# A change to a kernel

A Trainium2 kernel in raw Bass. Each change is traced through the code before it is run; then its result is given, and at the end why.

## The inputs

The reference program's inputs, by name, type and shape:

~~~text
L0_attn_x: float32 [16, 512, 128]
L0_attn_Wq: float32 [1024, 128]
L0_attn_Wk: float32 [256, 128]
L0_attn_Wv: float32 [256, 128]
L0_attn_Wo: float32 [128, 1024]
L0_attn_qA: float32 [8, 128]
L0_attn_qB: float32 [1024, 8]
L0_attn_kA: float32 [8, 128]
L0_attn_kB: float32 [256, 8]
L0_attn_vA: float32 [8, 128]
L0_attn_vB: float32 [256, 8]
L0_attn_oA: float32 [8, 1024]
L0_attn_oB: float32 [128, 8]
L0_ffn_router_w: float32 [128, 64]
L0_ffn_router_b: float32 [64]
L0_ffn_w1: float32 [64, 128, 32]
L0_ffn_b1: float32 [64, 32]
L0_ffn_w2: float32 [64, 32, 128]
L0_ffn_b2: float32 [64, 128]
L0_ffn_sw1: float32 [2, 128, 256]
L0_ffn_sb1: float32 [2, 256]
L0_ffn_sw2: float32 [2, 256, 128]
L0_ffn_sb2: float32 [2, 128]
~~~

## The kernel

This version passes the check below. Parts that the changes do not touch are left out, as marked.

~~~python
from contextlib import ExitStack
import concourse.bass as bass
from concourse import mybir
F32 = mybir.dt.float32
F32R = mybir.dt.float32r
ALU = mybir.AluOpType
ACT = mybir.ActivationFunctionType
AX_X = mybir.AxisListType.X
P = 128
NQ, NKV, HD, RANK = 16, 4, 64, 8
HALF = HD // 2
NE, EH, TOPK = 64, 32, 8
ES, HS = 2, 256
EPS = 1e-5
LORA_SCALE = 16 / RANK
QK_SCALE = HD ** -0.5
class Batch:
    def __init__(self, const, reg=None):
        self.const, self.reg = const, reg
        self.parity = const % 2
    def plus(self, n):
        return Batch(self.const + n, self.reg)
    def index(self):
        return self.const if self.reg is None else self.reg * 2 + self.const
    def nth(self, per_batch, k):
        base = self.const * per_batch + k
        return base if self.reg is None else self.reg * (2 * per_batch) + base
    def has(self, per_batch, k):
        return self.const * per_batch + k > 0
def layer_program(nc, ctx, args, x1_dram, out):
    (x, Wq, Wk, Wv, Wo, qA, qB, kA, kB, vA, vB, oA, oB, router_w, router_b,
     w1, b1, w2, b2, sw1, sb1, sw2, sb2, cos_t, sin_t, ident_d, sel_d, sel_m_d, one_hot_d, low_rows_d, spread_d) = args
    NB, S, D = x.shape
    TT = S // P
    PAIRS = NQ // 2
    GP = PAIRS // NKV
    PERIODS = PAIRS * TT // 2
    AHEAD = 5
    ALL = NB * PERIODS
    QKV = (NQ + 2 * NKV) * HD
    OCH = QKV // P
    PROJ = TT * (QKV // 512)
    EC = NE * EH // P
    EPC = P // EH
    SC = ES * HS // P
    CHUNKS = EC + SC
    LEAD = 4
    RING = LEAD + 1
    assert D == P and S == 512 and NB % 2 == 0 and NB >= 4 and CHUNKS % RING == 0
    assert (2 * (NB - 1)) % 3 == 0 and PERIODS == 16
    def sb(name, shape, dt=F32):
        return ctx.enter_context(nc.sbuf_tensor(name, shape, dt))
    def psum(name):
        return ctx.enter_context(nc.psum_tensor(name, [P, 512], F32))
    def sem(name):
        return ctx.enter_context(nc.semaphore(name))
    def next_tensor():
        return (nc.sbuf_base + 31) // 32 * 32
# ... lines 59 to 69 left out
    wqkv_hi = sb("wqkv_hi", [P, QKV], F32R)
    wqkv_lo = sb("wqkv_lo", [P, QKV], F32R)
    at_work = next_tensor()
    xt_hi = sb("xt_hi", [P, S], F32R)
    xt_lo = sb("xt_lo", [P, S], F32R)
# ... lines 75 to 82 left out
    O_RING = PAIRS + 2
    o_t = sb("o_t", [P, O_RING, S])
    wo_hi = sb("wo_hi", [P, PAIRS, D], F32R)
    wo_lo = sb("wo_lo", [P, PAIRS, D], F32R)
    o_hi = sb("o_hi", [P, 2, S], F32R)
    o_lo = sb("o_lo", [P, 2, S], F32R)
# ... lines 89 to 108 left out
    def over(start, *tensors):
        placed = []
        for name, shape, dt in tensors:
            placed.append(nc.alloc_sbuf_tensor_at(name, shape, dt, offset=start))
            size = 4
            for n in shape[1:]:
                size *= n
            start += size
        return placed
# ... lines 118 to 178 left out
    ps_pair = [ctx.enter_context(nc.psum_tensor(f"ps_pair{i}", [P, 2, 512], F32)) for i in range(2)]
    ps_out = psum("ps_out")
    ps_prep = psum("ps_prep")
    ps_post = psum("ps_post")
# ... lines 183 to 199 left out
    max_done = sem("max_done")
    max_turned = sem("max_turned")
    max_ready = sem("max_ready")
    pv_done = sem("pv_done")
    add_done = sem("add_done")
    half_added = sem("half_added")
    sums_done = sem("sums_done")
    o_copied = sem("o_copied")
    x_loaded = sem("x_loaded")
    prep_pe = sem("prep_pe")
    prep_free = sem("prep_free")
    prep_dve = sem("prep_dve")
    prep_stat = sem("prep_stat")
    prep_rstd = sem("prep_rstd")
    prep_chain = sem("prep_chain")
    post_chain = sem("post_chain")
    xt_hi_done = sem("xt_hi_done")
    roped = sem("roped")
    rope_sum = sem("rope_sum")
    stacked_hi = sem("stacked_hi")
    stacked = sem("stacked")
    spread_done = sem("spread_done")
    y_turned = sem("y_turned")
    inv_done = sem("inv_done")
    inv_hi_done = sem("inv_hi_done")
    inv_lo_done = sem("inv_lo_done")
    scaled = sem("scaled")
    o_high = sem("o_high")
    o_low = sem("o_low")
    projected = sem("projected")
    y_copied = sem("y_copied")
    post_stat = sem("post_stat")
    post_rstd = sem("post_rstd")
    x_again_loaded = sem("x_again_loaded")
    post_dve = sem("post_dve")
    x1_done = sem("x1_done")
    x1_stored = sem("x1_stored")
    loaded_small = sem("loaded_small")
    loaded_w1 = sem("loaded_w1")
    loaded_w2 = sem("loaded_w2")
    loaded_spread = sem("loaded_spread")
    set_pe2 = sem("set_pe2")
    set_act2 = sem("set_act2")
    set_dve2 = sem("set_dve2")
    xe_loaded = sem("xe_loaded")
    norm_dve = sem("norm_dve")
    norm_stat = sem("norm_stat")
    norm_rstd = sem("norm_rstd")
    norm_chain = sem("norm_chain")
    ye_chain = sem("ye_chain")
    prep_pe2 = sem("prep_pe2")
    xe_copied = sem("xe_copied")
    split_dve = sem("split_dve")
    route_dve = sem("route_dve")
    route_exp = sem("route_exp")
    weight_ready = sem("weight_ready")
    up_done = sem("up_done")
    activated = sem("activated")
    weighted = sem("weighted")
    gated_hi_done = sem("gated_hi_done")
    gated_lo_done = sem("gated_lo_done")
# ... lines 261 to 269 left out
    def step(s):
        t = s // 2 % PERIODS
        return t // 2, 2 * (t % 2) + s % 2
    def q_of(b, pair, part):
        return q_block[(2 * b + pair // 4) % 3][:, part, pair % 4, :]
    def tile_and_columns(n):
        return (n, 2) if n < TT else ((n - TT) % TT, (n - TT) // TT)
    PROJ_AT = [r for r in range(PERIODS - 1) if r % 4 != 3]
    TURN_AT = [((r + 1, 3), (r + 2, 2), (r + 1, 3))[r % 4] for r in PROJ_AT[:-1]] + [(PERIODS, 3)]
    assert len(PROJ_AT) == PROJ
    first_jobs = [("x", 0), ("proj", 0)]
    for n in range(PROJ):
        if n + 1 < PROJ:
            first_jobs.append(("proj", n + 1))
        first_jobs.append(("turn", n))
    prep_jobs = {(4 * g - 2, 3): ("max", g, 0) for g in range(1, ALL // 4)}
    for c in range(1, NB):
        first = (c - 1) * PERIODS
        prep_jobs[first - 1, 3] = ("x", c, 0)
        for n in range(PROJ):
            prep_jobs[first + PROJ_AT[n], 1] = ("proj", c, n)
            prep_jobs[first + TURN_AT[n][0], TURN_AT[n][1]] = ("turn", c, n)
    prep_order = sorted(prep_jobs)
    assert len(prep_order) == ALL // 4 - 1 + (NB - 1) * (1 + 2 * PROJ)
    counted = [(0,) + job for job in first_jobs] + [(c, kind, n) for kind, c, n in (prep_jobs[at] for at in prep_order) if kind != "max"]
    position = {job: k for k, job in enumerate(counted)}
    def prepared(c, job):
        return position[(c,) + job] + 1
    def job_at(t, side):
        return prep_jobs.get((t, side), (None, 0, 0))
    def prep_bank(c, job):
        if c == 0 and job[0] == "proj":
            return half_bank[job[1] % 3]
        if c == 0 and job[0] == "turn":
            return (half_bank[3], ps_sum[:])[job[1] % 2]
        return ps_prep[:]
    X_STATS, X_NORM = 13, 14
    INV_HI = 1
    SPREAD = 2
    O_SPLIT = 5
    O_PROJ = 6
    Y_COPY, Y_NORMED = 14, 15
    def spread_at(r, side):
        pair = 2 * (r - SPREAD) + (side == 4)
        return pair if 0 <= pair < PAIRS else None
    def spread_bank(pair, alone):
        return half_bank[pair % 4] if alone else ps_post[:]
    def lora_of(o):
        return 0 if o < 8 else 1 if o < 10 else 2
    ROUTER_AT = {"stats": -8, "out": -6, "turn": -4, "split": -3, "logits": -2, "shift": -1, "exp": 0, "probs": 1,
                 "top": 2, "match": 3, "pick": 4, "weigh": 5, "low": 6, "turn_weights": 9, "copy": 10}
    ROUTER_FIRST = {"stats": 0, "out": 2, "turn": 4, "split": 5, "logits": 5, "shift": 6, "exp": 7, "probs": 8,
                    "top": 9, "match": 10, "pick": 11, "weigh": 12, "low": 13, "turn_weights": 14, "copy": 14}
    Y_TURN, Y_STATS, Y_NORM, Y_SUM = 2, 7, 9, 11
    ROUTE_PE = 3
    ROUTE = 11
    A_BIAS, A_BIAS_SPLIT, A_W1_SPLIT, A_SPREAD_COPY, A_W2_SPLIT = 1, 2, 3, 8, 9
    A_STATS, A_NORM, A_TURN, A_LOGITS, A_SHIFT, A_PICK, A_TURN_W = 10, 11, 12, 12, 13, 14, 15
    PIECES = CHUNKS * P // 512
    SET_DVE = 4 + 4 * PIECES
    x_tiles = x.rearrange("b (t p) d -> p (b t) d", p=P)
    x1_tiles = x1_dram.rearrange("b (t p) d -> p (b t) d", p=P)
    out_tiles = out.rearrange("b (t p) d -> p (b t) d", p=P)
    block = ctx.enter_context(nc.Block())
    def slots(slot):
        for n in range(NB):
            slot(Batch(n), left=NB - 1 - n, first=n == 0)
    def routed(b, c, stage):
        at = ROUTER_AT[stage]
        if b.const == 0 and c == ROUTER_FIRST[stage]:
            return Batch(1)
        if at < 0 and c == at + CHUNKS and b.const + 2 < NB:
            return b.plus(2)
        if at >= 0 and c == at and b.const > 0 and b.const + 1 < NB:
            return b.plus(1)
        return None
    @block.sync
    def _(sp):
# ... lines 348 to 366 left out
        def load_x(c):
            sp.wait_ge(prep_dve, c.nth(1, 0))
            sp.dma_start(x_in[:], x_tiles[:, bass.ds(c.index() * TT, TT), :]).then_inc(x_loaded, 16)
        def store_x1(a):
            sp.wait_ge(x1_done, a.nth(1, 1))
            sp.dma_start(x1_tiles[:, bass.ds(a.index() * TT, TT), :], x1).then_inc(x1_stored, 16)
        def load_x_again(a):
            if a.has(1, 0):
                sp.wait_ge(x1_done, a.nth(1, 0))
            sp.dma_start(x_again[:], x_tiles[:, bass.ds(a.index() * TT, TT), :]).then_inc(x_again_loaded, 16)
        def load_x1(c):
            sp.wait_ge(norm_dve, c.nth(1, 0))
            sp.dma_start(x_in[:], x1_tiles[:, bass.ds(c.index() * TT, TT), :]).then_inc(xe_loaded, 16)
        def load_again(a):
            if a.has(1, 0):
                sp.wait_ge(out_done, a.nth(1, 0))
            sp.dma_start(xe_again[:], x1_tiles[:, bass.ds(a.index() * TT, TT), :]).then_inc(xe_again_loaded, 16)
        def store(a):
            sp.wait_ge(out_done, a.nth(1, 1))
            sp.dma_start(out_tiles[:, bass.ds(a.index() * TT, TT), :], out_sb[:]).then_inc(out_stored, 16)
        def load_experts():
            sp.wait_ge(stacked, PROJ * NB)
            sp.dma_start(w1_sb[:, 0:EC * P].rearrange("d (e h) -> d e h", e=NE), w1.rearrange("e d h -> d e h")).then_inc(loaded_w1, 16)
            sp.dma_start(w1_sb[:, EC * P:CHUNKS * P].rearrange("d (e h) -> d e h", e=ES), sw1.rearrange("e d h -> d e h")).then_inc(loaded_w1, 16)
            sp.dma_start(w2_sb[:, 0:EC * D].rearrange("p (c d) -> p c d", d=D), w2.rearrange("(c e) h d -> (e h) c d", e=EPC)).then_inc(loaded_w2, 16)
            sp.dma_start(w2_sb[:, EC * D:CHUNKS * D].rearrange("p (c d) -> p c d", d=D), sw2.rearrange("e (c h) d -> h (e c) d", h=P)).then_inc(loaded_w2, 16)
        def load_spread():
            sp.wait_ge(pv_done, ALL - PERIODS)
            sp.dma_start(spread_raw[:], spread_d).then_inc(loaded_spread, 16)
        def load_first_x1():
            sp.wait_ge(x1_stored, 16)
            sp.wait_ge(set_dve2, 4 + 2 * PIECES)
            sp.dma_start(x_in[:], x1_tiles[:, 0:TT, :]).then_inc(xe_loaded, 16)
        def slot(b, left=0, first=False):
            if left >= 2:
                load_x(b.plus(2))
            if not left:
                load_experts()
                load_spread()
                load_first_x1()
            if not first:
                load_x_again(b.plus(-1))
                store_x1(b.plus(-1))
        def experts_slot(b, left=0, first=False):
            if left >= 2:
                load_x1(b.plus(2))
            if not first:
                load_again(b.plus(-1))
                store(b.plus(-1))
# ... lines 416 to 428 left out
    def _(pool):
# ... lines 430 to 432 left out
        def rstd_of(which, b, stat, done, chain, chain_value):
            pool.wait_ge(stat, b.nth(1, 1))
            nc.gpsimd.tensor_tensor(rstd[:, which, :], mean_var[:, which, :, 1], eps[:], ALU.add).then_inc(chain, 1)
            pool.wait_ge(chain, chain_value)
            nc.gpsimd.tensor_tensor(rstd[:, which, :], rstd[:, which, :], minus_half[:], ALU.pow).then_inc(done, 1)
# ... lines 438 to 450 left out
        def add_probs(t):
# ... lines 452 to 457 left out
            if t % 2 == 0:
                nc.gpsimd.tensor_tensor(total, probs[:, at, :, :], probs[:, at + 1, :, :], ALU.add).then_inc(add_done, 1)
            else:
                pool.wait_ge(exp_done, 2 * t + 1)
                pool.wait_ge(add_done, t)
                nc.gpsimd.tensor_tensor(total, total, probs[:, at, :, :], ALU.add).then_inc(half_added, 1)
                pool.wait_ge(exp_done, 2 * t + 2)
                pool.wait_ge(half_added, t // 2 + 1)
                nc.gpsimd.tensor_tensor(total, total, probs[:, at + 1, :, :], ALU.add).then_inc(add_done, 1)
        def out_low(a, pair):
            n = a * PAIRS + pair
            pool.wait_ge(o_high, n + 1)
            if n >= 2:
                pool.wait_ge(projected, n - 1)
            nc.gpsimd.tensor_tensor(o_lo[:, n % 2, :], o_t[:, n % O_RING, :], o_hi[:, n % 2, :].bitcast(F32),
                                    ALU.subtract).then_inc(o_low, 1)
        def gate_lo(b, c):
            pool.wait_ge(gated_hi_done, b.nth(CHUNKS, c + 1))
            if b.has(CHUNKS, c + 1 - RING):
                pool.wait_ge(down_done, b.nth(CHUNKS, c + 1 - RING))
            nc.gpsimd.tensor_tensor(gated_lo[:, c % RING, :], gated[:, c % RING, :], gated_hi[:, c % RING, :].bitcast(F32),
                                    ALU.subtract).then_inc(gated_lo_done, 1)
# ... lines 480 to 494 left out
        def experts_slot(b, left=0, first=False):
            for c in range(CHUNKS):
                if c + LEAD < CHUNKS:
                    gate_lo(b, c + LEAD)
                elif left:
                    gate_lo(b.plus(1), c + LEAD - CHUNKS)
                n = routed(b, c, "stats")
                if n:
                    rstd_of(2, n, norm_stat, norm_rstd, norm_chain, n.const + 1)
                if not first and c == Y_STATS:
                    rstd_of(3, b.plus(-1), post_stat2, post_rstd2, ye_chain, b.const)
# ... lines 506 to 512 left out
        for pair in range(PAIRS):
# ... lines 514 to 520 left out
    def _(act):
        def x_hi(c):
            act.wait_ge(prep_pe, prepared(c, ("x", 0)))
            nc.scalar.activation(xt_hi[:], ps_prep[:], ACT.Copy).then_inc(xt_hi_done, 1)
        def stack_hi(c, n):
            tt, col = tile_and_columns(n)
            cols = slice(tt * P, tt * P + P)
            act.wait_ge(prep_pe, prepared(c, ("turn", n)))
            bank = prep_bank(c, ("turn", n))
            if col < 2:
# ... lines 531 to 536 left out
            if c >= 2 and tt == 0:
                act.wait_ge(st_done, 2 * (c - 1) * PERIODS)
            nc.scalar.activation(k_pair[c % 2][:, :, 0, cols], bank.rearrange("p (h t) -> p h t", h=NKV), ACT.Copy).then_inc(stacked_hi, 1)
        def exp(s):
            act.wait_ge(st_done, s + 1)
            t = s // 2
            if s % 2 == 0 and t >= 2:
                act.wait_ge(pv_done, t - 1)
                act.wait_ge(add_done, t - 1)
            nc.scalar.activation(probs[:, s % 4, :, :], ps_pair[s % 2][:], ACT.Exp).then_inc(exp_done, 1)
        def copy_max(g):
            act.wait_ge(max_turned, g + 1)
            nc.scalar.activation(max_rows[:, g % 2, :], ps_prep[:], ACT.Copy).then_inc(max_ready, 1)
        def copy_out(n):
            act.wait_ge(pv_done, 2 * n + 2)
            if n >= O_RING:
                act.wait_ge(o_low, n + 1 - O_RING)
            nc.scalar.activation(o_t[:, n % O_RING, :], ps_out[:], ACT.Copy).then_inc(o_copied, 1)
        def inverse_hi(a):
            act.wait_ge(inv_done, a + 1)
            nc.scalar.activation(inv_hi[:], inv_sum[:], ACT.Copy).then_inc(inv_hi_done, 1)
        def out_hi(a, pair):
            n = a * PAIRS + pair
            act.wait_ge(scaled, n + 1)
            if n >= 2:
                act.wait_ge(projected, n - 1)
            nc.scalar.activation(o_hi[:, n % 2, :], o_t[:, n % O_RING, :], ACT.Copy).then_inc(o_high, 1)
        def copy_y(a):
            act.wait_ge(projected, (a + 1) * PAIRS)
            if a > 0:
                act.wait_ge(x1_stored, 16 * a)
            nc.scalar.activation(y_t[:], ps_post[:], ACT.Copy).then_inc(y_copied, 1)
        def copy_xe(c):
            act.wait_ge(prep_pe2, c.nth(ROUTE_PE, 1))
            if c.has(2, 0):
                act.wait_ge(split_dve, c.nth(2, 0))
            nc.scalar.activation(xe_t[:], ps_prep[:], ACT.Copy).then_inc(xe_copied, 1)
        def activate(b, c):
            act.wait_ge(up_done, b.nth(CHUNKS, c + 1))
            if c < EC:
                if b.has(EC, max(c + 1 - RING, 0)):
                    act.wait_ge(weighted, b.nth(EC, max(c + 1 - RING, 0)))
                dst = hidden
            else:
                act.wait_ge(gated_lo_done, b.nth(CHUNKS, c + 1 - RING))
                dst = gated
            nc.scalar.activation(dst[:, c % RING, :], ps_hidden[c % 2], ACT.Silu, bias=bias_cols[:, c:c + 1]).then_inc(activated, 1)
        def gate_hi(b, c):
            if c < EC:
                act.wait_ge(weighted, b.nth(EC, c + 1))
            else:
                act.wait_ge(activated, b.nth(CHUNKS, c + 1))
            if b.has(CHUNKS, c + 1 - RING):
                act.wait_ge(down_done, b.nth(CHUNKS, c + 1 - RING))
            nc.scalar.activation(gated_hi[:, c % RING, :], gated[:, c % RING, :], ACT.Copy).then_inc(gated_hi_done, 1)
        def exponentials(c):
            act.wait_ge(route_dve, c.nth(ROUTE, 3))
            nc.scalar.activation(expo[:], logits[:], ACT.Exp).then_inc(route_exp, 1)
        def copy_ye(b):
            act.wait_ge(down_done, b.nth(CHUNKS, CHUNKS))
            if b.has(1, 0):
                act.wait_ge(post_pe2, b.nth(1, 0))
            nc.scalar.activation(ye_t[:], ps_y[b.parity][:], ACT.Identity, bias=sb2_sum[:, 0:1]).then_inc(ye_copied, 1)
# ... lines 600 to 670 left out
        for n in range(PROJ):
            if n == 1:
                act.wait_ge(set_pe, 5)
                nc.scalar.activation(wo_fold[:, 0, :], ps_out[:], ACT.Copy)
                nc.scalar.activation(wo_fold[:, 1, :], ps_post[:], ACT.Copy).then_inc(set_act, 1)
            stack_hi(0, n)
        copy_max(0)
# ... lines 678 to 682 left out
        for pair in range(PAIRS):
# ... lines 684 to 694 left out
    def _(dve):
        def variance(which, src, stat):
            for t in range(TT):
                nc.vector.bn_stats(stats[:, which, t, :], src[:, t, :])
            dve.drain()
            for t in range(TT):
                last = nc.vector.bn_aggr(mean_var[:, which, t, :], stats[:, which, t, :])
            last.then_inc(stat, 1)
        def normalise(which, out, src, t):
            return nc.vector.tensor_scalar(out[:, t, :], src[:, t, :], mean_var[:, which, t, 0:1], rstd[:, which, t:t + 1],
                                           ALU.subtract, ALU.mult)
        def norm_x(c):
            dve.wait_ge(x_loaded, c.nth(16, 16))
            variance(0, x_in, prep_stat)
        def norm_x_out(c):
            dve.wait_ge(prep_rstd, c + 1)
            if c > 0:
                dve.wait_ge(prep_pe, prepared(c - 1, ("x", 0)))
            for t in range(TT):
                last = normalise(0, x_norm, x_in, t)
            last.then_inc(prep_dve, 1)
        def x_lo(c):
            dve.wait_ge(xt_hi_done, c + 1)
            nc.vector.tensor_tensor(xt_lo[:], ps_prep[:], xt_hi[:].bitcast(F32), ALU.subtract).then_inc(prep_free, 1)
        def rope_products(c, n):
            (tt, col), r = tile_and_columns(n), n % 2
            dve.wait_ge(prep_pe, prepared(c, ("proj", n)))
            width = 512 if col < 2 else NKV * HD
            bank = prep_bank(c, ("proj", n))
            src = bank[:, 0:width].rearrange("p (h i) -> p h i", i=HALF)
            cs = cos_sb[:, tt, :].unsqueeze(1).to_broadcast([P, width // HALF, HALF])
            sn = sin_sb[:, tt, :].unsqueeze(1).to_broadcast([P, width // HALF, HALF])
            nc.vector.tensor_tensor(rope_c[r][:, 0:width].rearrange("p (h i) -> p h i", i=HALF), src, cs, ALU.mult)
            if col == 2:
                if c >= 2:
                    dve.wait_ge(pv_done, (c - 1) * PERIODS)
                nc.vector.tensor_copy(v_sb[c % 2][:, tt, :], bank[:, width:512])
            dst = rope_s[r][:, 0:512] if col < 2 else rope_c[r][:, width:512]
            nc.vector.tensor_tensor(dst.rearrange("p (h i) -> p h i", i=HALF), src, sn,
                                    ALU.mult).then_inc(roped, 1)
        def stack_lo(c, n):
            tt, col = tile_and_columns(n)
            cols = slice(tt * P, tt * P + P)
            bank = prep_bank(c, ("turn", n))
            dve.wait_ge(stacked_hi, c * PROJ + n + 1)
            if col < 2:
                q = q_block[(2 * c + col) % 3]
                nc.vector.tensor_tensor(q[:, 1, :, cols], bank.rearrange("p (h t) -> p h t", h=4), q[:, 0, :, cols].bitcast(F32),
                                        ALU.subtract).then_inc(stacked, 1)
                return
            heads = k_pair[c % 2][:, :, :, cols]
            nc.vector.tensor_tensor(heads[:, :, 1, :], bank.rearrange("p (h t) -> p h t", h=NKV), heads[:, :, 0, :].bitcast(F32),
                                    ALU.subtract).then_inc(stacked, 1)
        def maxima(u):
            c, i = u // 2, u % 2
            group, pair, qt = c // 4, c % PERIODS // 2, 2 * (c % 2) + i
            dve.wait_ge(s_done, u + 1)
            if c % 4 == 0 and i == 0 and group >= 2:
                dve.wait_ge(max_turned, group - 1)
            nc.vector.reduce_max(neg_max[:, group % 2, qt, pair % GP:P:HD], ps_pair[i][:], AX_X, negate=True).then_inc(max_done, 1)
        def inverse(a):
            dve.wait_ge(sums_done, (a + 1) * PAIRS)
            nc.vector.reciprocal(inv_sum[:], ps_sum[:, 0:S // 2]).then_inc(inv_done, 1)
        def inverse_lo(a):
            dve.wait_ge(inv_hi_done, a + 1)
            nc.vector.scalar_tensor_tensor(inv_split[:], inv_hi[:].bitcast(F32), low_rows[:, 0:1], inv_sum[:],
                                           ALU.mult, ALU.add).then_inc(inv_lo_done, 1)
        def scale_out(a, pair, alone=False):
            n = a * PAIRS + pair
            dve.wait_ge(spread_done, n + 1)
            dve.wait_ge(o_copied, n + 1)
            nc.vector.tensor_tensor(o_t[:, n % O_RING, :], o_t[:, n % O_RING, :], spread_bank(pair, alone), ALU.mult).then_inc(scaled, 1)
        def y_stats(a):
            dve.wait_ge(y_turned, a + 1)
            variance(1, ps_post[:].rearrange("p (t d) -> p t d", t=TT), post_stat)
        def y_norm(a):
            dve.wait_ge(post_rstd, a + 1)
            for t in range(TT):
                last = normalise(1, x1, ps_post[:].rearrange("p (t d) -> p t d", t=TT), t)
            last.then_inc(post_dve, 1)
        def residual(a):
            dve.wait_ge(post_dve, a + 1)
            dve.wait_ge(x_again_loaded, 16 * (a + 1))
            nc.vector.tensor_tensor(x1, x1, x_again[:], ALU.add).then_inc(x1_done, 1)
        def norm_xe(c):
            dve.wait_ge(xe_loaded, c.nth(16, 16))
            variance(2, x_in, norm_stat)
        def norm_xe_out(c):
            dve.wait_ge(norm_rstd, c.nth(1, 1))
            if c.has(ROUTE_PE, 1 - ROUTE_PE):
                dve.wait_ge(prep_pe2, c.nth(ROUTE_PE, 1 - ROUTE_PE))
            for t in range(TT):
                last = normalise(2, x_norm, x_in, t)
            last.then_inc(norm_dve, 1)
        def split_x(c):
            dve.wait_ge(xe_copied, c.nth(1, 1))
            if c.has(CHUNKS, -CHUNKS):
                dve.wait_ge(up_done, c.nth(CHUNKS, -CHUNKS))
            nc.vector.tensor_copy(xe_hi[c.parity][:], xe_t[:]).then_inc(split_dve, 1)
            dve.wait_ge(split_dve, c.nth(2, 1))
            nc.vector.tensor_tensor(xe_lo[c.parity][:], xe_t[:], xe_hi[c.parity][:].bitcast(F32), ALU.subtract).then_inc(split_dve, 1)
        def per_token(k):
            return small[:, k, :].unsqueeze(2).to_broadcast([P, TT, NE])
        def shift_logits(c):
            dve.wait_ge(prep_pe2, c.nth(ROUTE_PE, 2))
            bias = router_bias[:].unsqueeze(1).to_broadcast([P, TT, NE])
            nc.vector.tensor_tensor(logits[:], ps_prep[:, 0:TT * NE].rearrange("p (t e) -> p t e", t=TT), bias, ALU.add).then_inc(route_dve, 1)
            dve.wait_ge(route_dve, c.nth(ROUTE, 1))
            nc.vector.reduce_max(small[:, 0, :], logits[:], AX_X, negate=True).then_inc(route_dve, 1)
            dve.wait_ge(route_dve, c.nth(ROUTE, 2))
            nc.vector.tensor_tensor(logits[:], logits[:], per_token(0), ALU.add).then_inc(route_dve, 1)
        def probabilities(c):
            dve.wait_ge(route_exp, c.nth(1, 1))
            nc.vector.reduce_sum(small[:, 1, :], expo[:], AX_X).then_inc(route_dve, 1)
            dve.wait_ge(route_dve, c.nth(ROUTE, 4))
            nc.vector.reciprocal(small[:, 2, :], small[:, 1, :]).then_inc(route_dve, 1)
            dve.wait_ge(route_dve, c.nth(ROUTE, 5))
            nc.vector.tensor_tensor(expo[:], expo[:], per_token(2), ALU.mult).then_inc(route_dve, 1)
        def top(c):
            dve.drain()
            for t in range(TT):
                last = nc.vector.max(top8[:, t, :], expo[:, t, :])
            last.then_inc(route_dve, 1)
        def match(c):
            dve.wait_ge(route_dve, c.nth(ROUTE, 7))
            nc.vector.reduce_sum(small[:, 3, :], top8[:], AX_X)
            for t in range(TT):
                last = nc.vector.match_replace(chosen[:, t, :], top8[:, t, :], expo[:, t, :], -1.0)
            last.then_inc(route_dve, 1)
        def pick(c):
            dve.wait_ge(route_dve, c.nth(ROUTE, 8))
            nc.vector.scalar_tensor_tensor(weights[:], chosen[:], 0.0, expo[:], ALU.is_lt, ALU.mult)
            nc.vector.reciprocal(small[:, 4, :], small[:, 3, :]).then_inc(route_dve, 1)
        def weigh(c):
            dve.wait_ge(route_dve, c.nth(ROUTE, 9))
            nc.vector.tensor_tensor(weights[:], weights[:], per_token(4), ALU.mult).then_inc(route_dve, 1)
            dve.wait_ge(route_dve, c.nth(ROUTE, 10))
            if c.has(ROUTE_PE, 0):
                dve.wait_ge(prep_pe2, c.nth(ROUTE_PE, 0))
            nc.vector.tensor_copy(weight_split[:, :, 0, :].bitcast(F32R), weights[:]).then_inc(weight_ready, 1)
        def weigh_lo(c):
            dve.wait_ge(weight_ready, c.nth(2, 1))
            nc.vector.tensor_tensor(weight_split[:, :, 1, :], weights[:], weight_split[:, :, 0, :], ALU.subtract).then_inc(weight_ready, 1)
        def copy_weights(c):
            dve.wait_ge(prep_pe2, c.nth(ROUTE_PE, 3))
            if c.has(CHUNKS, -CHUNKS):
                dve.wait_ge(down_done, c.nth(CHUNKS, -CHUNKS))
            nc.vector.tensor_copy(weight_t[c.parity][:], ps_prep[:]).then_inc(route_dve, 1)
        def weigh_hidden(b, c):
            dve.wait_ge(activated, b.nth(CHUNKS, c + 1))
            if b.has(CHUNKS, c + 1 - RING):
                dve.wait_ge(gated_lo_done, b.nth(CHUNKS, c + 1 - RING))
            nc.vector.tensor_tensor(gated[:, c % RING, :], hidden[:, c % RING, :], ps_weight[c % 3], ALU.mult).then_inc(weighted, 1)
        def ye_stats(a):
            dve.wait_ge(post_pe2, a.nth(1, 1))
            variance(3, ps_y[a.parity][:].rearrange("p (t d) -> p t d", t=TT), post_stat2)
        def ye_norm(a):
            dve.wait_ge(post_rstd2, a.nth(1, 1))
            if a.has(16, 0):
                dve.wait_ge(out_stored, a.nth(16, 0))
            for t in range(TT):
                last = normalise(3, out_sb, ps_y[a.parity][:].rearrange("p (t d) -> p t d", t=TT), t)
            last.then_inc(post_dve2, 1)
        def ye_sum(a):
            dve.wait_ge(post_dve2, a.nth(1, 1))
            dve.wait_ge(xe_again_loaded, a.nth(16, 16))
            nc.vector.tensor_tensor(out_sb[:], out_sb[:], xe_again[:], ALU.add).then_inc(out_done, 1)
        ROUTER = [("stats", norm_xe), ("out", norm_xe_out), ("split", split_x), ("shift", shift_logits), ("probs", probabilities),
                  ("top", top), ("match", match), ("pick", pick), ("weigh", weigh), ("low", weigh_lo), ("copy", copy_weights)]
        def split_weights(raw, hi, lo, loaded, piece, done_before):
            if piece == 0:
                dve.wait_ge(loaded, 32)
            cols = slice(512 * piece, 512 * piece + 512)
            nc.vector.tensor_copy(hi[:, cols], raw[:, cols]).then_inc(set_dve2, 1)
            dve.wait_ge(set_dve2, done_before + 2 * piece + 1)
            nc.vector.tensor_tensor(lo[:, cols], raw[:, cols], hi[:, cols].bitcast(F32), ALU.subtract).then_inc(set_dve2, 1)
        def ahead(r):
            if r == A_BIAS_SPLIT:
                dve.wait_ge(loaded_small, 7 * 16)
                dve.wait_ge(set_act2, 1)
                nc.vector.tensor_tensor(sb2_sum[:], bias_cols[:, CHUNKS:CHUNKS + 1], bias_cols[:, CHUNKS + 1:CHUNKS + 2], ALU.add).then_inc(set_dve2, 1)
                nc.vector.tensor_copy(b2_hi[:], b2_sb[:]).then_inc(set_dve2, 1)
                dve.wait_ge(set_dve2, 2)
                nc.vector.tensor_tensor(b2_lo[:], b2_sb[:], b2_hi[:].bitcast(F32), ALU.subtract).then_inc(set_dve2, 1)
            if A_W1_SPLIT <= r < A_W1_SPLIT + PIECES:
                split_weights(w1_sb, w1_hi, w1_lo, loaded_w1, r - A_W1_SPLIT, 3)
            if r == A_SPREAD_COPY:
                dve.wait_ge(loaded_spread, 16)
                dve.wait_ge(st_done, 2 * (ALL - PERIODS // 2))
                nc.vector.tensor_copy(spread[:], spread_raw[:]).then_inc(set_dve2, 1)
            if A_W2_SPLIT <= r < A_W2_SPLIT + PIECES:
                split_weights(w2_sb, w2_hi, w2_lo, loaded_w2, r - A_W2_SPLIT, 4 + 2 * PIECES)
            if r == A_STATS:
                norm_xe(Batch(0))
            if r == A_NORM:
                norm_xe_out(Batch(0))
            if r == A_TURN:
                split_x(Batch(0))
            if r == A_SHIFT:
                probabilities(Batch(0))
            if r == A_PICK:
                top(Batch(0))
                match(Batch(0))
                pick(Batch(0))
                weigh(Batch(0))
                weigh_lo(Batch(0))
            if r == A_TURN_W:
                copy_weights(Batch(0))
        def slot(b):
            last = b == NB - 1
            for r in range(PERIODS):
                t = b * PERIODS + r
                if b > 0 and spread_at(r - 1, 4) is not None:
                    scale_out(b - 1, spread_at(r - 1, 4))
                kind, c, n = job_at(t - 1, 3)
                if kind == "turn":
                    stack_lo(c, n)
                if kind == "x" and t > 0:
                    x_lo(c)
                if r == Y_NORMED and b > 0:
                    y_stats(b - 1)
                if last and r == A_SHIFT:
                    shift_logits(Batch(0))
                if b > 0 and spread_at(r, 1) is not None:
                    scale_out(b - 1, spread_at(r, 1))
                kind, c, n = job_at(t, 1)
                if kind == "proj":
                    rope_products(c, n)
                if t + AHEAD < ALL:
                    maxima(2 * (t + AHEAD))
                    maxima(2 * (t + AHEAD) + 1)
                kind, c, n = job_at(t, 2)
                if kind == "turn":
                    stack_lo(c, n)
                if b > 0 and r == 0:
                    inverse(b - 1)
                if b > 0 and r == INV_HI:
                    inverse_lo(b - 1)
                if r == X_STATS and b + 2 < NB:
                    norm_x(Batch(b + 2))
                if r == X_NORM and b + 2 < NB:
                    norm_x_out(b + 2)
                if r == Y_NORMED and b > 0:
                    y_norm(b - 1)
                    residual(b - 1)
                if last:
                    ahead(r)
        def experts_slot(b, left=0, first=False):
            for c in range(CHUNKS):
                if c + LEAD < EC:
                    weigh_hidden(b, c + LEAD)
                elif left and c + LEAD >= CHUNKS:
                    weigh_hidden(b.plus(1), c + LEAD - CHUNKS)
                for name, stage in ROUTER:
                    n = routed(b, c, name)
                    if n:
                        stage(n)
                if not first and c == Y_STATS:
                    ye_stats(b.plus(-1))
                if not first and c == Y_NORM:
                    ye_norm(b.plus(-1))
                if not first and c == Y_SUM:
                    ye_sum(b.plus(-1))
        nc.vector.memset(neg_max[:], 0.0)
# ... lines 959 to 964 left out
        for n in range(3):
            cols = slice(512 * n, 512 * n + 512)
            dve.wait_ge(set_act, 2 + n)
            nc.vector.tensor_copy(wqkv_hi[:, cols], w_fold[:, n, :]).then_inc(set_dve, 1)
            dve.wait_ge(set_dve, 2 + 2 * n)
            nc.vector.tensor_tensor(wqkv_lo[:, cols], w_fold[:, n, :], wqkv_hi[:, cols].bitcast(F32), ALU.subtract).then_inc(set_dve, 1)
        norm_x(Batch(1))
        for n in range(PROJ + 2):
# ... lines 973 to 976 left out
        dve.wait_ge(set_act, 5)
        nc.vector.tensor_copy(wo_hi[:].rearrange("p (a c) d -> p a (c d)", a=2), wo_fold).then_inc(set_dve, 1)
        dve.wait_ge(set_dve, 8)
        nc.vector.tensor_tensor(wo_lo[:].rearrange("p (a c) d -> p a (c d)", a=2), wo_fold,
                                wo_hi[:].rearrange("p (a c) d -> p a (c d)", a=2).bitcast(F32), ALU.subtract).then_inc(set_dve, 1)
        norm_x_out(1)
        for u in range(2 * AHEAD):
# ... lines 984 to 989 left out
        for pair in range(PAIRS):
# ... lines 991 to 1001 left out
    def _(pe):
        mm, turn = nc.tensor.matmul, nc.tensor.transpose
        def turn_x(c):
            pe.wait_ge(prep_dve, c + 1)
            for t in range(TT):
                last = turn(ps_prep[:, t * P:(t + 1) * P], x_norm[:, t, :], ident[:])
            last.then_inc(prep_pe, 1)
        def wait_first_free(job):
            kind, n = job
            if kind == "proj" and n == 0:
                pe.wait_ge(prep_free, 1)
            if kind == "proj" and n >= 3:
                pe.wait_ge(roped, n - 2)
            if kind == "turn" and n >= 2:
                pe.wait_ge(stacked, n - 1)
        def wait_prep_free(t, side):
            k = prep_order.index((t, side))
            if k == 0:
                pe.wait_ge(stacked, PROJ)
                return
            wait_prep_read(prep_jobs[prep_order[k - 1]])
        def wait_prep_read(job):
            kind, c, n = job
            if kind == "x":
                pe.wait_ge(prep_free, c + 1)
            if kind == "max":
                pe.wait_ge(max_ready, c + 1)
            if kind == "proj":
                pe.wait_ge(roped, c * PROJ + n + 1)
            if kind == "turn":
                pe.wait_ge(stacked, c * PROJ + n + 1)
        def do_job(c, job):
# ... lines 1034 to 1038 left out
            if job[0] == "proj":
                rows, cols = slice(tt * P, tt * P + P), slice(col * 512, col * 512 + 512)
                mm(bank, xt_hi[:, rows], wqkv_hi[:, cols], start=True, stop=False)
                mm(bank, xt_hi[:, rows], wqkv_lo[:, cols], start=False, stop=False)
                mm(bank, xt_lo[:, rows], wqkv_hi[:, cols], start=False, stop=True).then_inc(prep_pe, 1)
            else:
                pe.wait_ge(rope_sum, c * PROJ + n + 1)
                src = (rope_c if col < 2 else rope_s)[n % 2]
                for h in range(4):
                    last = turn(bank[:, h * P:(h + 1) * P], src[:, h * P:(h + 1) * P], ident[:])
                last.then_inc(prep_pe, 1)
        def scores(u, ahead=True):
            c, i = u // 2, u % 2
            b, pair, qt = c // PERIODS, c % PERIODS // 2, 2 * (c % 2) + i
            if pair % (PAIRS // 2) == 0:
                pe.wait_ge(stacked, b * PROJ + TT + (TT if pair else 0) + qt + 1)
            if ahead:
                pe.wait_ge(exp_done, u - 2 * AHEAD + 1)
            elif c > 0:
                pe.wait_ge(max_done, u - 1)
            q, k = q_of(b, pair, 0), k_pair[b % 2]
            for j in range(2):
                rows = slice(j * HD, j * HD + HD)
                last = mm(ps_pair[i][:, j, :], q[rows, qt * P:(qt + 1) * P], k[rows, pair // GP, 0, :], start=True, stop=True)
            last.then_inc(s_done, 1)
        def turn_max(g):
            pe.wait_ge(max_done, 8 * (g + 1))
            for qt in range(TT):
                last = turn(ps_prep[:, qt * P:(qt + 1) * P], neg_max[:, g % 2, qt, :], ident[:])
            last.then_inc(max_turned, 1)
# ... lines 1069 to 1089 left out
        def attend(t):
            b = t // PERIODS
            pe.wait_ge(exp_done, 2 * t + 2)
            if t % 2 == 0 and t > 0:
                pe.wait_ge(o_copied, t // 2)
            for s in (2 * t, 2 * t + 1):
                pair, kt = step(s)
                for j in range(2):
                    kv = pair // GP
                    last = mm(ps_out[HD * j:HD * j + HD, :], v_sb[b % 2][:, kt, kv * HD:(kv + 1) * HD], probs[:, s % 4, j, :],
                              start=(kt == 0), stop=(kt == TT - 1))
            last.then_inc(pv_done, 1)
        def row_sums(n):
            b, pair = n // PAIRS, n % PAIRS
            pe.wait_ge(add_done, 2 * n + 2)
            if pair == 0 and b > 0:
                pe.wait_ge(inv_done, b)
            for j in range(2):
                for half in range(2):
                    g = 32 * (2 * j + half)
                    last = mm(ps_sum[g:g + 32, 0:S // 2], one_hot[:, pair, :], probs_sum[:, n % 2, j, half * (S // 2):(half + 1) * (S // 2)],
                              start=(pair == 0), stop=(pair == PAIRS - 1))
            last.then_inc(sums_done, 1)
        def spread_inverse(a, pair, alone=False):
            if pair == 0:
                pe.wait_ge(inv_lo_done, a + 1)
                if not alone and a > 0:
                    pe.wait_ge(post_dve, a)
            elif not alone:
                pe.wait_ge(scaled, a * PAIRS + pair)
            elif pair >= 4:
                pe.wait_ge(scaled, a * PAIRS + pair - 3)
            bank = spread_bank(pair, alone)
            for half in range(2):
                last = mm(bank[:, half * (S // 2):(half + 1) * (S // 2)], sel[:, pair, half, :], inv_split[:], start=True, stop=True)
            last.then_inc(spread_done, 1)
        def project(a, pair, alone=False):
            n = a * PAIRS + pair
            if pair == 0 and not alone:
                pe.wait_ge(scaled, a * PAIRS + PAIRS)
            if pair == 0 and alone:
                pe.wait_ge(post_dve, a)
            pe.wait_ge(o_low, n + 1)
            mm(ps_post[:], wo_hi[:, pair, :], o_hi[:, n % 2, :], start=(pair == 0), stop=False)
            mm(ps_post[:], wo_lo[:, pair, :], o_hi[:, n % 2, :], start=False, stop=False)
            mm(ps_post[:], wo_hi[:, pair, :], o_lo[:, n % 2, :], start=False, stop=(pair == PAIRS - 1)).then_inc(projected, 1)
        def turn_y(a):
            pe.wait_ge(y_copied, a + 1)
            for t in range(TT):
                last = turn(ps_post[:, t * P:(t + 1) * P], y_t[:, t * P:(t + 1) * P], ident[:])
            last.then_inc(y_turned, 1)
        def turn_xe(c):
            pe.wait_ge(norm_dve, c.nth(1, 1))
            if c.has(ROUTE, 0):
                pe.wait_ge(route_dve, c.nth(ROUTE, 0))
            for t in range(TT):
                last = turn(ps_prep[:, t * P:(t + 1) * P], x_norm[:, t, :], ident[:])
            last.then_inc(prep_pe2, 1)
        def make_logits(c):
            pe.wait_ge(xe_copied, c.nth(1, 1))
            for t in range(TT):
                last = mm(ps_prep[:, t * NE:(t + 1) * NE], xe_t[:, t * P:(t + 1) * P], router_sb[:], start=True, stop=True)
            last.then_inc(prep_pe2, 1)
        def turn_weights(c):
            pe.wait_ge(weight_ready, c.nth(2, 2))
            for t in range(TT):
                last = turn(ps_prep[:, t * P:(t + 1) * P], weight_split[:, t, :, :].rearrange("p a e -> p (a e)"), ident[:])
            last.then_inc(prep_pe2, 1)
        def up(b, c):
            if c == 0:
                pe.wait_ge(split_dve, b.nth(2, 2))
                pe.wait_ge(route_dve, b.nth(ROUTE, ROUTE))
            if b.has(CHUNKS, c - 1):
                pe.wait_ge(activated, b.nth(CHUNKS, c - 1))
            if c < EC:
                if b.has(EC, max(c - 2, 0)):
                    pe.wait_ge(weighted, b.nth(EC, max(c - 2, 0)))
                mm(ps_weight[c % 3], spread[:, c * P:(c + 1) * P], weight_t[b.parity][:], start=True, stop=True)
            cols = slice(c * P, (c + 1) * P)
            out = ps_hidden[c % 2]
            mm(out, w1_hi[:, cols], xe_hi[b.parity][:], start=True, stop=False)
            mm(out, w1_hi[:, cols], xe_lo[b.parity][:], start=False, stop=False)
            mm(out, w1_lo[:, cols], xe_hi[b.parity][:], start=False, stop=True).then_inc(up_done, 1)
        def down(b, c):
            out = ps_y[b.parity][:]
# ... lines 1175 to 1184 left out
            pe.wait_ge(gated_lo_done, b.nth(CHUNKS, c + 1))
            mm(out, w2_hi[:, c * D:(c + 1) * D], gated_lo[:, c % RING, :], start=False, stop=(c == CHUNKS - 1)).then_inc(down_done, 1)
        def turn_ye(a):
            pe.wait_ge(ye_copied, a.nth(1, 1))
            for t in range(TT):
                last = turn(ps_y[a.parity][:, t * P:(t + 1) * P], ye_t[:, t * P:(t + 1) * P], ident[:])
            last.then_inc(post_pe2, 1)
        def prepare(t, side):
            kind, c, n = job_at(t, side)
            if kind is None:
                return
            wait_prep_free(t, side)
            if kind == "max":
                turn_max(c)
            else:
                do_job(c, (kind, n))
        def ahead(r, side):
            if side == 1 and r == A_BIAS:
                pe.wait_ge(loaded_small, 7 * 16)
                pe.wait_ge(stacked, PROJ * NB)
                turn(ps_prep[:, 0:CHUNKS + ES], bias_rows[:], ident[0:CHUNKS + ES, 0:CHUNKS + ES]).then_inc(set_pe2, 1)
            if side == 1 and r == A_BIAS + 1:
                pe.wait_ge(set_act2, 1)
            if side == 1 and r == A_TURN:
                pe.wait_ge(max_ready, 4 * NB)
                turn_xe(Batch(0))
            if side == 2 and r == A_LOGITS:
                make_logits(Batch(0))
            if side == 1 and r == A_TURN_W:
                turn_weights(Batch(0))
        def slot(b):
            for r in range(PERIODS):
                t = b * PERIODS + r
                scores_t(2 * t)
                scores_t(2 * t + 1)
                if b > 0 and spread_at(r, 1) is not None:
                    spread_inverse(b - 1, spread_at(r, 1))
                if b == NB - 1:
                    ahead(r, 1)
                prepare(t, 1)
                if b > 0 and O_PROJ <= r < O_PROJ + PAIRS:
                    project(b - 1, r - O_PROJ)
                if t + AHEAD < ALL:
                    scores(2 * (t + AHEAD))
                    scores(2 * (t + AHEAD) + 1)
                prepare(t, 2)
                if t > 0:
                    attend(t - 1)
                if t % 2 == 0 and t > 0:
                    row_sums(t // 2 - 1)
                prepare(t, 3)
                if b > 0 and r == Y_COPY:
                    turn_y(b - 1)
                if b > 0 and spread_at(r, 4) is not None:
                    spread_inverse(b - 1, spread_at(r, 4))
                if b == NB - 1:
                    ahead(r, 2)
        def experts_slot(b, left=0, first=False):
            for c in range(CHUNKS):
                down(b, c)
                if c + LEAD < CHUNKS:
                    up(b, c + LEAD)
                elif left:
                    up(b.plus(1), c + LEAD - CHUNKS)
                n = routed(b, c, "turn")
                if n:
                    turn_xe(n)
                n = routed(b, c, "logits")
                if n:
                    make_logits(n)
                n = routed(b, c, "turn_weights")
                if n:
                    turn_weights(n)
                if not first and c == Y_TURN:
                    turn_ye(b.plus(-1))
        pe.wait_ge(ident_loaded, 16)
# ... lines 1261 to 1296 left out
        for pair in range(PAIRS + 3):
# ... lines 1298 to 1308 left out
def layer_kernel(nc, x, Wq, Wk, Wv, Wo, qA, qB, kA, kB, vA, vB, oA, oB, router_w, router_b,
                 w1, b1, w2, b2, sw1, sb1, sw2, sb2, cos_t, sin_t, ident_d, sel_d, sel_m_d, one_hot_d, low_rows_d, spread_d, out):
    x1_dram = nc.dram_tensor("x_after_attention", x.shape, F32, kind="Internal").ap()
    with ExitStack() as ctx:
        layer_program(nc, ctx, (x, Wq, Wk, Wv, Wo, qA, qB, kA, kB, vA, vB, oA, oB, router_w, router_b,
                                w1, b1, w2, b2, sw1, sb1, sw2, sb2, cos_t, sin_t, ident_d, sel_d, sel_m_d, one_hot_d, low_rows_d,
                                spread_d), x1_dram, out)
_INS = ['L0_attn_x', 'L0_attn_Wq', 'L0_attn_Wk', 'L0_attn_Wv', 'L0_attn_Wo', 'L0_attn_qA', 'L0_attn_qB', 'L0_attn_kA',
# ... lines 1317 to 1322 left out
    def tiled(a):
        return np.ascontiguousarray(a.astype(np.float32).reshape(seq // P, P, HALF).transpose(1, 0, 2))
    pairs, row = NQ // 2, np.arange(P)
# ... lines 1326 to 1341 left out
def kernel(**inputs):
# ... lines 1343 to 1350 left out
    args = [nc.dram_tensor(name, a.shape, _mybir.dt.from_np(a.dtype), kind="ExternalInput").ap()
            for name, a in arrays.items()]
    args.append(nc.dram_tensor("out_0_dram", shape, _mybir.dt.float32, kind="ExternalOutput").ap())
# ... lines 1354 to 1357 left out
~~~

## The check

Each version is built for the chip and then run in the instruction-level simulator with its race detector on. The run must end, and the outputs must be finite and agree with the reference within bounds. A version can fail by a data race, a semaphore race, a deadlock, NaN or inf, wrong values, a read of memory that it has not written, or a refusal by the build. The simulator fills memory that was never written with NaN and refuses most reads of bytes that still belong to an earlier tile.

## Change 1, to the kernel above

~~~diff
--- before.py
+++ after.py
@@ -227,6 +227,7 @@
     o_high = sem("o_high")
     o_low = sem("o_low")
     projected = sem("projected")
+    half_projected = sem("half_projected")
     y_copied = sem("y_copied")
     post_stat = sem("post_stat")
     post_rstd = sem("post_rstd")
@@ -309,6 +310,9 @@
     O_SPLIT = 5
     O_PROJ = 6
     Y_COPY, Y_NORMED = 14, 15
+    BOTH = [r for r in PROJ_AT if O_PROJ <= r < O_PROJ + PAIRS]
+    def joint(b, r):
+        return 0 < b < NB - 1 and r in BOTH
     def spread_at(r, side):
         pair = 2 * (r - SPREAD) + (side == 4)
         return pair if 0 <= pair < PAIRS else None
@@ -918,11 +922,13 @@
                 if b > 0 and spread_at(r, 1) is not None:
                     scale_out(b - 1, spread_at(r, 1))
                 kind, c, n = job_at(t, 1)
-                if kind == "proj":
+                if kind == "proj" and not joint(b, r):
                     rope_products(c, n)
                 if t + AHEAD < ALL:
                     maxima(2 * (t + AHEAD))
                     maxima(2 * (t + AHEAD) + 1)
+                if joint(b, r):
+                    rope_products(c, n)
                 kind, c, n = job_at(t, 2)
                 if kind == "turn":
                     stack_lo(c, n)
@@ -1133,6 +1139,35 @@
             mm(ps_post[:], wo_hi[:, pair, :], o_hi[:, n % 2, :], start=(pair == 0), stop=False)
             mm(ps_post[:], wo_lo[:, pair, :], o_hi[:, n % 2, :], start=False, stop=False)
             mm(ps_post[:], wo_hi[:, pair, :], o_lo[:, n % 2, :], start=False, stop=(pair == PAIRS - 1)).then_inc(projected, 1)
+        def project_halves(t, second):
+            kind, c, n = job_at(t, 1)
+            a, r = t // PERIODS - 1, t % PERIODS
+            pair = r - O_PROJ
+            at = a * PAIRS + pair
+            (tt, col), bank = tile_and_columns(n), prep_bank(c, (kind, n))
+            tokens, cols = slice(tt * P, tt * P + P), slice(col * 512, col * 512 + 512)
+            rows_in, rows_out = slice(0, HD), slice(HD, P)
+            if second:
+                rows_in, rows_out = rows_out, rows_in
+                pe.wait_ge(half_projected, 2 * (a * len(BOTH) + BOTH.index(r) + 1))
+            else:
+                wait_prep_free(t, 1)
+                if pair == 0:
+                    pe.wait_ge(scaled, at + PAIRS)
+                pe.wait_ge(o_low, at + 1)
+            inward = [(xt_hi, wqkv_hi), (xt_hi, wqkv_lo), (xt_lo, wqkv_hi)]
+            outward = [(wo_hi, o_hi), (wo_lo, o_hi), (wo_hi, o_lo)]
+            for term, ((xt, w), (wo, o)) in enumerate(zip(inward, outward)):
+                begin, end = not second and term == 0, second and term == 2
+                last_in = mm(bank, xt[rows_in, tokens], w[rows_in, cols], start=begin, stop=end)
+                last_out = mm(ps_post[:], wo[rows_out, pair, :], o[rows_out, at % 2, :], start=begin and pair == 0,
+                              stop=end and pair == PAIRS - 1)
+            if second:
+                last_in.then_inc(prep_pe, 1)
+                last_out.then_inc(projected, 1)
+            else:
+                last_in.then_inc(half_projected, 1)
+                last_out.then_inc(half_projected, 1)
         def turn_y(a):
             pe.wait_ge(y_copied, a + 1)
             for t in range(TT):
@@ -1221,12 +1256,17 @@
                     spread_inverse(b - 1, spread_at(r, 1))
                 if b == NB - 1:
                     ahead(r, 1)
-                prepare(t, 1)
-                if b > 0 and O_PROJ <= r < O_PROJ + PAIRS:
-                    project(b - 1, r - O_PROJ)
+                if joint(b, r):
+                    project_halves(t, False)
+                else:
+                    prepare(t, 1)
+                    if b > 0 and O_PROJ <= r < O_PROJ + PAIRS:
+                        project(b - 1, r - O_PROJ)
                 if t + AHEAD < ALL:
                     scores(2 * (t + AHEAD))
                     scores(2 * (t + AHEAD) + 1)
+                if joint(b, r):
+                    project_halves(t, True)
                 prepare(t, 2)
                 if t > 0:
                     attend(t - 1)
~~~

### Trace

1. The diff, in order.
- New semaphore `half_projected`.
- `BOTH` and `joint(b, r)`: no memory touched.
- DVE `slot`: in joint slots `rope_products` moves behind the two `maxima`.
- PE `project_halves`: the qkv projection (bank `ps_prep`) and the output projection (bank `ps_post`) are split into K=64 row halves. It reads `xt_*`, `wqkv_*`, `wo_*`, `o_*`; it increments `half_projected`, then `prep_pe` and `projected`.
- PE `slot`: the first halves go before `scores`, the second halves after.

2. Which slots are joint? `PROJ_AT` is 0,1,2,4,5,6,8,9,10,12,13,14, twelve entries, equal to `PROJ` = 4*3. Those in 6..13 give `BOTH` = [6,8,9,10,12,13], with pairs 0,2,3,4,6,7. Slots 7 and 11 keep the full `project` for pairs 1 and 5, so `projected` still rises eight times per batch, in order. For 0 < b < NB-1, `prep_jobs[first + PROJ_AT[n], 1]` with c = b+1 exists, so the kind is always "proj" and `prep_bank` gives `ps_prep`.

3. Counts of `half_projected`. At b=1, r=6: a=0, index 0, wait 2. Two increments come from the first halves. At r=9: index 2, wait 6. At b=2, r=13: a=1, index 5, wait 2*(6+5+1)=24, the total of twelve joint slots. Each wait needs every increment issued so far, and a later increment is issued only behind it. No other set of increments can meet it.

4. Arithmetic. The first halves use rows 0-63 inward and 64-127 outward; the second halves swap them. Each product sees both row halves for all three terms. Inward, `start` is true only for the first half's term 0. Outward it also needs pair 0. The second halves never start. In between only `scores` runs, into `ps_pair`, so no zero region of either bank is cleared. `stop` falls on the last term of the second half, and for `ps_post` only at pair 7, which r=13 reaches. The sums match apart from rounding order.

5. Operand legality. Both operands of each matmul start at the same partition, 0 or 64. The moving width is 512 and each output is one bank. `scores` already slices K=64 rows in that way. All names are written earlier: `o_lo` is covered by `o_low`, `at + 1`; `o_hi` by `out_low`'s wait on `o_high`; `xt_lo` by the prep chain.

6. Row tiles in one bank. The PSUM page of the Trainium skill says that two TensorE writes from different row tiles of one tiling mode into one bank x quadrant collide, so program order alone is not enough. Inside a half, the inward tile writes `ps_prep` and the outward tile writes `ps_post`: different banks. Between the halves each bank changes row tile, and `pe.wait_ge(half_projected, ...)` waits for both last matmuls. Earlier terms on the same tile complete first, as matmuls complete in program order.

7. Does `ps_prep` also change tile safely from slot to slot? At r=8 the second half ends on rows 64-127; r=9 begins on rows 0-63. The preceding prep job of (9,1) is (8,1), so `wait_prep_free` waits for that job's `roped`, which follows `prep_pe` on `last_in`. At r=10 the previous job is the turn at (9,3), and `stacked` is awaited. Both are closed by completion semaphores.

8. The same question for `ps_post`. r=8 ends outward on rows 0-63 with `last_out`, issued after `last_in`; r=9 begins outward on rows 64-127. `roped` covers only `last_in`. `o_low`, at+1, rests on `projected`, at-1, so it covers pair at-2, not at-1. No semaphore names this `last_out` directly. What lies between? `attend(7)` is issued after the second half and contracts over all 128 partitions of `v_sb` and `probs`. It shares rows 0-63 with `last_out` and rows 64-127 with the next first half, so neither can overlap past it in the array, and its matmuls of 512 columns separate them. Starts and completions of matmuls also follow program order. In time, `last_in`'s completion, a rope of several DVE operations, and `roped` come before the r=9 write. r=12 to 13 has the same shape, with `attend(11)` between; r=9 to 10 also has a full turn with a `stacked` wait. A real overlap is excluded; what remains is whether the race detector accepts this ordering through the full-height matmul.

9. Full against half: r=6 to 7, 7 to 8, 10 to 11 and 11 to 12. A full matmul shares row groups with each half, and full-height work intervenes too. At r=6 `ps_post` was last used by `spread_inverse`; the wait `scaled`, at+8, shows that DVE has read it.

10. Readers of what is split. `rope_products` waits for `prep_pe`, raised on the final inward matmul. `out_hi` and `out_low` reuse `o_hi`/`o_lo` at `projected`, n-1, raised on the final outward matmul, after both halves have read them. `copy_y` waits for (a+1)*8 and r=13 raises the eighth. `turn_y` comes at r=14.

11. `rope_c[n % 2]` reuse. Proj n=7 (r=9) overwrites what turn 5 at (7,3) read; n=8 (r=10) what turn 6 at (9,3) read. Both turns precede the proj on PE and in the `prep_pe` count. The move makes the write later, so these stay covered.

12. Deadlock from the move? DVE at t now needs `s_done` for 2(t+5)+1 before `rope_products`. PE issues those scores behind the first halves, whose waits are those of the old `prepare` and `project` at that place. `scores` needs `exp_done` 2t+1 and 2t+2. `exp(2t)` needs `pv_done` and `add_done` t-1, hence `attend(t-2)`, from slot t-1. For `stacked`, the only joint slot with pair%4==0 is r=12 (c%16 = 1): qt=3 needs 12b'+8, which turn n=7 at (11,2) provides in slot 11. The second halves wait only for PE's own first halves, then `roped` follows; turns at (9,3) and (13,3) come later on PE. Pool's slot body is left out, so where the rope sum stands cannot be read. It would close a cycle if it stood ahead of `add_probs(t-2)` or of that slot's `out_low`, for which no printed line speaks.

13. Weighing. Values, counts, flags and buffer reuse close. The riskiest new access is the r=9 (and r=13) first outward write to `ps_post` after the previous slot's opposite row tile, ordered by full-height `attend` matmuls rather than by a direct wait; a data race report would be the first failure. Within a slot the line `pe.wait_ge(half_projected, ...)` closes the change of tile. The forecast is that the version passes.

Verdict before the run: it passes the check (chance of passing: 73 in 100).

### Result

The version failed with a data race.

~~~text
PsumBankConflict: PSUM bank conflict (core 0): PE WRITE(ps_post) and the earlier PE WRITE(ps_post) both use PSUM bank 6, partitions 0-31, and nothing orders them: the earlier instruction is PE instruction #999 and engine PE is only synchronized with PE instructions through #998. PSUM collision: two Tensor Engine matmuls from different row tiles (stationary operands at SBUF partitions 0 and 64, tiling mode 64x128) write the same PSUM bank quadrant (partitions 0-127 and 0-127) without ordering. The PE array runs different row tiles of one tiling mode concurrently; on trn2 this is NRT error 1004 (PSUM_COLLISION) at 4 or more fp32 columns per matmul and silently wrong sums at 1-2 columns.
Prior Instruction I-15174 :  PE Matmult out=[dt.float32@ps_post_set:[[512, 128], [1, 512]]] in=[dt.float32r@o_lo_set:[[1024, 64], [1, 512]], dt.float32r@wo_hi_set+256:[[1024, 64], [1, 128]]] start_tensor_calc=False stop_tensor_calc=False tile_size=(64, 128) tile_position=(0, 0)  update:S[projected]++1
Current Instruction I-15206 :  PE Matmult out=[dt.float32@ps_post_set:[[512, 128], [1, 512]]] in=[dt.float32r@o_hi_set+66048:[[1024, 64], [1, 512]], dt.float32r@wo_hi_set+65920:[[1024, 64], [1, 128]]] start_tensor_calc=False stop_tensor_calc=False tile_size=(64, 128) tile_position=(64, 0) 
~~~

## Trying a fix

Steps 8 and 13 name this fault. PE instruction #999 is pair 2's `last_out` at r=9's predecessor (`wo_hi_set+256`, tile row 0); the current one is pair 3 (`wo_hi_set+65920`, tile row 64). The repair must await `projected` before changing tile, also at r=13.

~~~diff
--- before.py
+++ after.py
@@ -1155,4 +1155,6 @@
                 if pair == 0:
                     pe.wait_ge(scaled, at + PAIRS)
+                else:
+                    pe.wait_ge(projected, at)
                 pe.wait_ge(o_low, at + 1)
             inward = [(xt_hi, wqkv_hi), (xt_hi, wqkv_lo), (xt_lo, wqkv_hi)]
~~~

Before pair p of batch a, exactly a * PAIRS + p increments of `projected` have been issued, so `at` demands the completion of the previous `last_out`. The next increment stands behind the wait, and all counted ones stand before it on PE, so neither a semaphore race nor a deadlock arises. Pair 0 stays guarded by `scaled`. The remaining risk is a second conflict later in the run, for instance in the change of DVE order; that seems small. Chance of passing: 88 in 100.

The patched version passed the check.

The run confirms that the patch cures the fault with a completion wait; the patched version was not run on a chip. It gives up any overlap of the previous slot's `last_out` with the next first halves at r=9 and r=13. At r=8, 10 and 12 the `stacked` wait for the turn one slot earlier already covers it. Issuing `last_out` before `last_in` is another place to mend, untried.

## Why change 1 failed

The deciding rule is in the message and on the PSUM page of the Trainium skill: different row tiles may not access one bank at the same time, and software must order them. Before the change, `project` used full-height matmuls on `ps_post`, so there was no second row tile and queue order was enough. Whether this pair would overlap on silicon is not run: the work between makes it unlikely, but no page makes that an ordering.

The trace in hindsight. Step 8 reached the exact pair and wrote "No semaphore names this `last_out` directly", then closed it with "A real overlap is excluded". It assumed that full-height `attend` matmuls and the duration of the rope operations order the two tiles. The PSUM page demands synchronization by software, and matmuls that start and complete in program order still run row tiles concurrently. Its own count, `roped` up to `last_in` and `o_low` up to pair at-2, already gave the failure. Step 13 repeated the closure, although it ranked this access riskiest.

Step 9 leans on the same full-height argument. What supports it better is the message's limit to row tiles of one tiling mode, and the patched version adds no wait before the full `project` calls. Steps 3, 6 and 7 hold on recount.

To carry over. When a matmul is split into row-half tiles, each change of row tile on the same quadrants of a PSUM bank, across loop trips as well as inside one, needs an explicit drain, or a wait that covers the last matmul into them; the completion of that matmul or of a later one on PE serves. A semaphore raised by a neighbouring matmul issued just before it is one instruction short.
